# A change to a kernel

A Trainium2 kernel in Tile for eight cores. Each change is traced through the code before it is run; then its result is given, and at the end why.

## The inputs

From the reference program:

~~~python
kernel_name = 'mk_adj_preln_d4_adj_r2_39b4b2'
~~~

The reference program's inputs, by name, type and shape, before any split over the cores:

~~~text
x: bfloat16 [2048, 256]
adj: bfloat16 [2048, 2048]
L0_gnn_Wks: bfloat16 [8, 256, 64]
L0_gnn_Wqs: bfloat16 [8, 256, 64]
L0_gnn_Wvs: bfloat16 [8, 256, 64]
L0_gnn_Wo: bfloat16 [8, 64, 256]
L1_gnn_W: bfloat16 [256, 256]
L1_gnn_b: bfloat16 [256]
L2_gnn_W1: bfloat16 [128, 256]
L2_gnn_b1: bfloat16 [128]
L2_gnn_W2: bfloat16 [256, 128]
L2_gnn_b2: bfloat16 [256]
L3_gnn_W_node: bfloat16 [256, 256]
L3_gnn_b_node: bfloat16 [256]
L3_gnn_K: bfloat16 [4, 256, 256]
L3_gnn_A_self: bfloat16 [4, 256]
L3_gnn_A_neigh: bfloat16 [4, 256]
~~~

## The kernel

This version passes the check below.

~~~python
import math
import concourse.bass as bass
import concourse.tile as tile
from concourse import mybir
BF = mybir.dt.bfloat16
F32 = mybir.dt.float32
ALU = mybir.AluOpType
ACTF = mybir.ActivationFunctionType
GROUPS = [list(range(8))]
EPS = 1e-5
def input_shard_spec():
    eight = ("core_a", "core_b", "hbm")
    return {"x": (eight, None), "adj": (eight, None)}
def kernel(tc: tile.TileContext, ins: dict, outs: list) -> None:
    nc = tc.nc
    x, adj, out = ins["x"], ins["adj"], outs[0]
    E = mybir.EngineType
    with (
        tc.sbuf_pool(name="const", bufs=1) as cp,
        tc.sbuf_pool(name="work", bufs=3) as wp,
        tc.psum_pool(name="ps_s", bufs=2) as ps_s,
        tc.psum_pool(name="ps_o", bufs=1) as ps_o,
        tc.psum_pool(name="ps_p", bufs=2) as ps_p,
        tc.psum_pool(name="ps_x", bufs=1) as ps_x,
        tc.manual_schedule(engines={E.PE, E.Activation, E.DVE, E.Pool, E.SP}),
    ):
        pid = nc.vector.partition_id()
        own = [nc.vector.snap(pid * 256 + t * 128, min_val=0, max_val=7 * 256 + 128) for t in range(2)]
        own2 = [nc.vector.snap(pid * 2 + t, min_val=0, max_val=15) for t in range(2)]
        nc.scalar.preload_act_table_set("natural_log_exp_and_others")
        xo = cp.tile([128, 2, 256], BF, name="xo")
        nc.sync.dma_start(out=xo[:], in_=x.rearrange("(t p) f -> p t f", p=128))
        wk = cp.tile([128, 2, 8, 64], BF, name="wk")
        wv = cp.tile([128, 2, 8, 64], BF, name="wv")
        wq = cp.tile([128, 2, 8, 64], BF, name="wq")
        def load_w(w, name, h0, h1):
            for t in range(2):
                nc.sync.dma_start(out=w[:, t, h0:h1, :], in_=ins[name][h0:h1, t * 128:(t + 1) * 128, :].rearrange("h p k -> p h k"))
        an = [cp.tile([128, 2048], BF, name=f"an{t}") for t in range(2)]
        load_w(wk, "L0_gnn_Wks", 0, 4)
        nc.sync.dma_start(out=an[0][:], in_=adj[0:128, :])
        load_w(wq, "L0_gnn_Wqs", 0, 4)
        load_w(wv, "L0_gnn_Wvs", 0, 4)
        nc.sync.dma_start(out=an[1][:], in_=adj[128:256, :])
        def late_loads():
            load_w(wk, "L0_gnn_Wks", 4, 8)
            load_w(wv, "L0_gnn_Wvs", 4, 8)
            load_w(wq, "L0_gnn_Wqs", 4, 8)
            nc.sync.dma_start(out=wo[:], in_=ins["L0_gnn_Wo"].rearrange("h k o -> (h k) o").rearrange("(g p) o -> p g o", p=128))
            nc.sync.dma_start(out=w1l[:], in_=ins["L1_gnn_W"].rearrange("(t p) o -> p t o", p=128))
            nc.sync.dma_start(out=b1l[:], in_=ins["L1_gnn_b"][None, :])
            nc.sync.dma_start(out=w2a[:], in_=ins["L2_gnn_W1"][:, :])
            nc.sync.dma_start(out=b2a[:], in_=ins["L2_gnn_b1"][:, None])
            nc.sync.dma_start(out=w2b[:], in_=ins["L2_gnn_W2"].rearrange("(t p) k -> p t k", p=128))
            nc.sync.dma_start(out=b2b[:], in_=ins["L2_gnn_b2"][None, :])
            nc.sync.dma_start(out=wn[:], in_=ins["L3_gnn_W_node"].rearrange("(t p) o -> p t o", p=128))
            nc.sync.dma_start(out=bn[:], in_=ins["L3_gnn_b_node"].rearrange("(t p) -> p t", p=128), allow_slow_non_contiguous=True)
            nc.sync.dma_start(out=k3[:], in_=ins["L3_gnn_K"].rearrange("h (t p) f -> p h t f", p=128))
        wo = cp.tile([128, 4, 256], BF, name="wo")
        w1l = cp.tile([128, 2, 256], BF, name="w1l")
        b1l = cp.tile([1, 256], BF, name="b1l")
        w2a = cp.tile([128, 256], BF, name="w2a")
        b2a = cp.tile([128, 1], BF, name="b2a")
        w2b = cp.tile([128, 2, 128], BF, name="w2b")
        b2b = cp.tile([1, 256], BF, name="b2b")
        wn = cp.tile([128, 2, 256], BF, name="wn")
        bn = cp.tile([128, 2], BF, name="bn")
        k3 = cp.tile([128, 4, 2, 256], BF, name="k3")
        idf = cp.tile([128, 128], F32, name="idf")
        ident = cp.tile([128, 128], BF, name="ident")
        idx = cp.tile([128, 128], BF, name="idx")
        ones = cp.tile([128, 128], BF, name="ones")
        epst = cp.tile([128, 1], F32, name="epst")
        nc.vector.memset(idf[:], 1.0)
        nc.gpsimd.affine_select(out=idf[:], in_=idf[:], pattern=[[-1, 128]], compare_op=ALU.is_equal, fill=0.0, base=0, channel_multiplier=1)
        nc.vector.memset(epst[:], EPS)
        nc.vector.memset(ones[:], 1.0)
        qbd = [cp.tile([128, 512], BF, name=f"qbd{g}") for g in range(4)]
        myk = [cp.tile([128, 256], BF, name=f"myk{g}") for g in range(4)]
        myv = cp.tile([128, 4, 2, 2, 65], BF, name="myv")
        nc.gpsimd.memset(myv[:, :, :, :, 64:65], 1.0)
        nc.gpsimd.memset(qbd[0][:], 0.0)
        pwarm = ps_s.tile([128, 2, 512], F32, tag="s", name="pwarm")
        def warm(n, pool=None):
            pz = pool.tile([128, 512], F32, tag="p", name="pwarm2")[:] if pool else pwarm[:, 0, :]
            for _ in range(n):
                nc.tensor.matmul(pz, lhsT=ones[:], rhs=qz[:], start=True, stop=True)
        qz = cp.tile([128, 512], BF, name="qz")
        nc.vector.memset(qz[:], 0.0)
        warm(7)
        evk = [cp.tile([128, 8, 256], BF, name=f"evk{g}") for g in range(4)]
        evv = [cp.tile([128, 8, 2, 2, 65], BF, name=f"evv{g}") for g in range(4)]
        class LayerNorm:
            def __init__(self, src, dst, factor=None, root=True):
                self.src, self.dst, self.factor, self.root = src, dst, factor, root
                self.st, self.mv, self.lv, self.rs = ([wp.tile([128, n], F32, tag=f"{c}{t}", name=f"{c}{t}") for t in range(2)] for c, n in (("st", 6), ("mv", 2), ("lv", 1), ("rs", 1)))
                self.rl = [wp.tile([128, 256], BF, tag=f"rl{t}", name=f"rl{t}") for t in range(2)]
            def stats(self, t):
                nc.vector.bn_stats(self.st[t][:], self.src(t))
                nc.vector.bn_aggr(self.mv[t][:], self.st[t][:])
            def deviation(self, t):
                if self.root:
                    nc.scalar.activation(self.rs[t][:], self.mv[t][:, 1:2], ACTF.Abs_reciprocal_sqrt, bias=epst[:])
                else:
                    nc.scalar.activation(self.lv[t][:], self.mv[t][:, 1:2], ACTF.Ln, bias=epst[:])
                    nc.scalar.activation(self.rs[t][:], self.lv[t][:], ACTF.Exp, scale=-0.5)
            def center(self, t):
                nc.vector.tensor_scalar(self.rl[t][:], self.src(t), self.mv[t][:, 0:1], 0.0, ALU.subtract, ALU.max)
            def scale(self, t):
                if self.factor is None:
                    nc.vector.tensor_scalar(self.dst(t), self.rl[t][:], self.rs[t][:], None, ALU.mult)
                else:
                    nc.vector.tensor_scalar(self.dst(t), self.rl[t][:], self.rs[t][:], self.factor(t), ALU.mult, ALU.mult)
        hno = cp.tile([128, 2, 256], BF, name="hno")
        hto = [cp.tile([128, 2, 128], BF, name=f"hto{t}") for t in range(2)]
        ln = LayerNorm(lambda t: xo[:, t, :], lambda t: hno[:, t, :], root=False)
        ln.stats(0)
        ln.deviation(0)
        ln.center(0)
        nc.vector.tensor_copy(ident[:], idf[:])
        ln.scale(0)
        ln.stats(1)
        ln.deviation(1)
        ln.center(1)
        def transpose_h(t):
            pt = ps_p.tile([128, 2, 128], BF, tag="p", name="pt")
            for f in range(2):
                nc.tensor.transpose(pt[:, f, :], hno[:, t, f * 128:(f + 1) * 128], ident[:])
            (nc.scalar.copy if t == 0 else nc.vector.tensor_copy)(hto[t][:], pt[:])
        transpose_h(0)
        warm(3)
        ln.scale(1)
        transpose_h(1)
        nc.vector.tensor_scalar(idx[:], idf[:], math.exp(0.01), None, ALU.mult)
        def project_k(g, copy):
            pk = ps_p.tile([128, 2, 128], F32, tag="p", name="pk")
            for t in range(2):
                for f in range(2):
                    nc.tensor.matmul(pk[:, t, :], lhsT=wk[:, f, 2 * g:2 * g + 2, :], rhs=hto[t][:, f, :], start=f == 0, stop=f == 1)
            copy(myk[g][:], pk[:].rearrange("p t i -> p (t i)"))
        def project_q(g, copy, pool=ps_p, tag="p"):
            pq = pool.tile([128, 2, 128], F32, tag=tag, name="pq")
            for t in range(2):
                for f in range(2):
                    nc.tensor.matmul(pq[:, t, :], lhsT=wq[:, f, 2 * g:2 * g + 2, :], rhs=hto[t][:, f, :], start=f == 0, stop=f == 1)
            for h in range(2):
                dst = qbd[g][h * 64:h * 64 + 64, :]
                dst = dst.rearrange("p (t h q) -> p t h q", t=2, h=2)[:, :, h, :] if g == 3 else dst.rearrange("p (h t q) -> p h t q", t=2, h=2)[:, h]
                copy(dst, pq[h * 64:h * 64 + 64])
        def project_v(g, copy):
            pv = ps_p.tile([128, 2, 2, 64], F32, tag="p", name="pv")
            for t in range(2):
                for f in range(2):
                    nc.tensor.matmul(pv[:, t], lhsT=hto[t][:, f, :], rhs=wv[:, f, 2 * g:2 * g + 2, :], start=f == 0, stop=f == 1)
            copy(myv[:, g, :, :, 0:64], pv[:])
        at = cp.tile([128, 16, 256], BF, name="at")
        am = [cp.tile([128, 4, 256], BF, name=f"am{c}") for c in range(4)]
        anb = [cp.tile([128, 128], BF, name=f"anb{t}") for t in range(2)]
        def self_loops(t):
            blk = an[t][:, bass.ds(own[t], 128)]
            nc.vector.tensor_copy(anb[t][:], blk)
            nc.vector.tensor_tensor(blk, anb[t][:], idx[:], ALU.max)
        st_pa = {}
        def adj_t(m):
            pool, tag = (ps_o, "o") if m == 0 else (ps_x, "x") if m % 4 else (ps_p, "p")
            pa = pool.tile([128, 2, 256], BF, tag=tag, name="pa")
            for j in range(2):
                for t in range(2):
                    nc.tensor.transpose(pa[:, j, t * 128:(t + 1) * 128], an[t][:, (m + j) * 128:(m + j + 1) * 128], ident[:])
            nc.vector.tensor_copy(am[m // 4][:, m % 4:m % 4 + 2, :], pa[:])
            nc.gpsimd.tensor_copy(at[:, m:m + 2, :], am[m // 4][:, m % 4:m % 4 + 2, :])
        def own_block():
            pa = ps_p.tile([128, 2, 128], BF, tag="p", name="pb")
            for t in range(2):
                nc.tensor.transpose(pa[:, t, :], anb[t][:], ident[:])
            for t in range(2):
                nc.vector.tensor_copy(at[:, bass.ds(own2[t], 1), t * 128:(t + 1) * 128], pa[:, t:t + 1, :])
        dg = cp.tile([128, 2], F32, name="dg")
        ri = cp.tile([128, 2], F32, name="ri")
        ide = cp.tile([128, 2], F32, name="ide")
        z = cp.tile([128, 2], F32, name="z")
        zb = cp.tile([128, 256], BF, name="zb")
        a3 = cp.tile([128, 16, 256], BF, name="a3")
        bb1 = cp.tile([128, 256], F32, name="bb1")
        w12 = cp.tile([128, 2, 256], BF, name="w12")
        b12 = cp.tile([128, 256], F32, name="b12")
        wnt = cp.tile([128, 2, 256], BF, name="wnt")
        w3 = cp.tile([128, 2, 256], BF, name="w3")
        b3 = cp.tile([128, 256], F32, name="b3")
        rsm = cp.tile([128, 2], F32, name="rsm")
        rnz = cp.tile([128, 2], F32, name="rnz")
        de = cp.tile([128, 2], F32, name="de")
        zd = cp.tile([128, 2, 128], BF, name="zd")
        w2bt = cp.tile([128, 256], BF, name="w2bt")
        b2r = cp.tile([128, 128], BF, name="b2r")
        bnr = cp.tile([128, 2, 128], BF, name="bnr")
        tri = cp.tile([128, 8, 256], BF, name="tri")
        trj = cp.tile([128, 16, 128], BF, name="trj")
        def row_sums(lvl):
            n = 8 >> lvl
            src = at if lvl == 0 else tri
            nc.gpsimd.tensor_tensor(tri[:, 0:n, :], src[:, 0:n, :], src[:, n:2 * n, :], ALU.add)
        def column_sums(lvl):
            n = 128 >> lvl
            src = at if lvl == 0 else trj
            nc.gpsimd.tensor_tensor(trj[:, :, 0:n], src[:, :, 0:n], src[:, :, n:2 * n], ALU.add)
        def degrees1():
            pd = ps_p.tile([128, 2], F32, tag="p", name="pd")
            for t in range(2):
                nc.tensor.matmul(pd[:, t:t + 1], lhsT=tri[:, 0, t * 128:(t + 1) * 128], rhs=ones[:, 0:1], start=t == 0, stop=True, skip_group_check=True)
            nc.vector.tensor_copy(dg[:], pd[:])
        def degrees2():
            nc.vector.tensor_scalar(rnz[:], dg[:], 1.0, 0.0, ALU.add, ALU.not_equal)
            nc.vector.tensor_scalar(rsm[:], dg[:], 1.0, 1e-30, ALU.add, ALU.max)
            nc.gpsimd.memset(ri[:], -0.5)
            nc.gpsimd.tensor_tensor(ri[:], rsm[:], ri[:], ALU.pow)
            nc.gpsimd.tensor_tensor(ri[:], ri[:], rnz[:], ALU.mult)
        def degrees3():
            nc.vector.tensor_scalar(z[:], dg[:], 0.0, None, ALU.is_equal)
            nc.vector.scalar_tensor_tensor(de[:], z[:], 2048.0, dg[:], ALU.mult, ALU.add)
            nc.vector.reciprocal(ide[:], de[:])
            for t in range(2):
                nc.vector.tensor_scalar(zd[:, t, :], ident[:], z[:, t:t + 1], None, ALU.mult)
        def degrees4():
            pz = ps_p.tile([128, 2, 128], F32, tag="p", name="pz")
            for t in range(2):
                nc.tensor.matmul(pz[:, t, :], lhsT=ones[:], rhs=zd[:, t, :], start=True, stop=True)
            nc.vector.tensor_copy(zb[:], pz[:].rearrange("p t i -> p (t i)"))
        def add_z(m0, m1):
            for m in range(m0, m1, 2):
                nc.gpsimd.tensor_tensor(a3[:, m:m + 2, :], at[:, m:m + 2, :], zb[:].unsqueeze(1).to_broadcast([128, 2, 256]), ALU.add)
        def weights1():
            pb = ps_p.tile([128, 256], F32, tag="p", name="pb1")
            nc.tensor.matmul(pb[:], lhsT=ones[0:1, :], rhs=b1l[:], start=True, stop=True)
            nc.scalar.copy(bb1[:], pb[:])
        def weights2a():
            pw = ps_p.tile([128, 256], BF, tag="p", name="pw")
            for t in range(2):
                nc.tensor.transpose(pw[:, t * 128:(t + 1) * 128], w2b[:, t, :], ident[:])
            nc.scalar.copy(w2bt[:], pw[:])
        def weights2b():
            pw2 = ps_p.tile([128, 2, 256], F32, tag="p", name="pw2")
            for f in range(2):
                nc.tensor.matmul(pw2[:, f, :], lhsT=w2a[:, f * 128:(f + 1) * 128], rhs=w2bt[:], start=True, stop=True)
            nc.scalar.copy(w12[:], pw2[:])
        def weights2c():
            pb2 = ps_p.tile([128, 256], F32, tag="p", name="pb2")
            nc.tensor.matmul(pb2[:], lhsT=b2r[:], rhs=w2bt[:], start=True, stop=False)
            nc.tensor.matmul(pb2[:], lhsT=ones[0:1, :], rhs=b2b[:], start=False, stop=True)
            nc.scalar.copy(b12[:], pb2[:])
        def weights3a():
            pwn = ps_s.tile([128, 2, 256], BF, tag="s", name="pwn")
            for t in range(2):
                for f in range(2):
                    nc.tensor.transpose(pwn[:, f, t * 128:(t + 1) * 128], wn[:, t, f * 128:(f + 1) * 128], ident[:])
            nc.scalar.copy(wnt[:], pwn[:])
        def weights3b(a):
            pw3 = ps_s.tile([128, 256], F32, tag="s", name="pw3")
            for h in range(4):
                for d in range(2):
                    nc.tensor.matmul(pw3[:], lhsT=wnt[:, d, a * 128:(a + 1) * 128], rhs=k3[:, h, d, :], start=h + d == 0, stop=h == 3 and d == 1)
            nc.scalar.mul(w3[:, a, :], pw3[:], 0.25)
        def weights3c():
            pb3 = ps_s.tile([128, 256], F32, tag="s", name="pb3")
            for h in range(4):
                for d in range(2):
                    nc.tensor.matmul(pb3[:], lhsT=bnr[:, d, :], rhs=k3[:, h, d, :], start=h + d == 0, stop=h == 3 and d == 1)
            nc.scalar.mul(b3[:], pb3[:], 0.25)
        st_e, st_s, st_po, st_on = {}, {}, {}, {}
        x1 = cp.tile([128, 2, 256], F32, name="x1")
        px = {}
        def scores(k):
            s = st_s[k] = ps_s.tile([128, 2, 512], F32, tag="s", name="s")
            if k < 24:
                g, c = divmod(k, 8)
                for i in range(2):
                    nc.tensor.matmul(s[:, i, :], lhsT=evk[g][:, c, i * 128:(i + 1) * 128], rhs=qbd[g][:], start=True, stop=True)
            else:
                t, c = divmod(k - 24, 4)
                for m in range(4):
                    nc.tensor.matmul(
                        s[:, m // 2, m % 2 * 256:m % 2 * 256 + 256], lhsT=evk[3][:, 2 * c + m // 2, m % 2 * 128:m % 2 * 128 + 128],
                        rhs=qbd[3][:, t * 256:t * 256 + 256], start=m % 2 == 0, stop=True, skip_group_check=True)
        def expo(k):
            e = st_e[k] = wp.tile([128, 1024], BF, tag="e", name="e", bufs=6)
            nc.scalar.activation(e[:], st_s.pop(k)[:].rearrange("p m q -> p (m q)"), ACTF.Exp, scale=0.125)
        def mask(k):
            e = st_e[k]
            if k < 24:
                e = e[:].rearrange("p (m h q) -> p m h q", m=2, h=2)
                a = am[k % 8 // 2][:, 2 * (k % 2):2 * (k % 2) + 2, :].unsqueeze(2).to_broadcast([128, 2, 2, 256])
            else:
                t, c = divmod(k - 24, 4)
                e = e[:].rearrange("p (m h q) -> p m h q", m=4, h=2)
                a = am[c][:, :, t * 128:t * 128 + 128].unsqueeze(2).to_broadcast([128, 4, 2, 128])
            nc.vector.tensor_tensor(e, e, a, ALU.mult)
        def values(k):
            if k < 24:
                g, c = divmod(k, 8)
                if c == 0:
                    st_po[g] = ps_o.tile([128, 2, 2, 65], F32, tag="o", name="po")
                po, e = st_po[g], st_e.pop(k)[:].rearrange("p (m h q) -> p m h q", m=2, h=2)
                for i in range(2):
                    for t in range(2):
                        for hh in range(2):
                            nc.tensor.matmul(
                                po[:, t, hh, :], lhsT=e[:, i, hh, t * 128:(t + 1) * 128], rhs=evv[g][:, c, i, hh, :],
                                start=c + i + t + hh == 0, stop=c == 7 and i == 1, skip_group_check=True)
            else:
                t, c = divmod(k - 24, 4)
                if c == 0:
                    st_po[3 + t] = ps_o.tile([128, 2, 65], F32, tag="o", name="po")
                po, e = st_po[3 + t], st_e.pop(k)[:].rearrange("p (m h q) -> p m h q", m=4, h=2)
                for m in range(4):
                    for hh in range(2):
                        nc.tensor.matmul(
                            po[:, hh, :], lhsT=e[:, m, hh, :], rhs=evv[3][:, 2 * c + m // 2, m % 2, hh, :],
                            start=c + m + hh == 0, stop=c == 3 and m == 3, skip_group_check=True)
        def normalize(g):
            po = st_po.pop(g)
            if g < 3:
                po = po[:].rearrange("p t h k -> p (t h) k")
            else:
                po = po[:]
            n = 4 if g < 3 else 2
            rec = rec_all[:, 4 * g:4 * g + 4] if g < 3 else rec_all[:, 6 + 2 * g:8 + 2 * g]
            on = st_on[g] = wp.tile([128, n, 64], BF, tag="on", name="on")
            nc.vector.reciprocal(rec, po[:, :, 64])
            nc.vector.tensor_tensor(on[:], po[:, :, 0:64], rec.unsqueeze(2).to_broadcast([128, n, 64]), ALU.mult)
        st_ot = {}
        rec_all = cp.tile([128, 16], F32, name="rec_all")
        okc = cp.tile([128, 16], F32, name="okc")
        okf = cp.tile([128, 16], BF, name="okf")
        okn = cp.tile([128, 1], BF, name="okn")
        oki = cp.tile([1, 1], mybir.dt.int32, name="oki")
        def safe_sums():
            nc.vector.tensor_scalar(okc[:], rec_all[:], 1e-18, 1e25, ALU.max, ALU.min)
            nc.vector.scalar_tensor_tensor(okf[:], okc[:], 1.0, rec_all[:], ALU.mult, ALU.is_equal, accum_out=okn[:])
            pk = ps_o.tile([1, 1], F32, tag="o", name="pok")
            nc.tensor.matmul(pk[:], lhsT=okn[:], rhs=ones[:, 0:1], start=True, stop=True)
            nc.scalar.copy(oki[:], pk[:])
        def exact_attention():
            bias = cp.tile([128, 2048], F32, name="xbias")
            sc = cp.tile([128, 2048], F32, name="xsc")
            pr = cp.tile([128, 2048], BF, name="xpr")
            prt = cp.tile([128, 16, 128], BF, name="xprt")
            mx = cp.tile([128, 1], F32, name="xmx")
            xrec = cp.tile([128, 1], F32, name="xrec")
            xon = cp.tile([128, 4, 2, 64], BF, name="xon")
            xot = cp.tile([128, 4, 128], BF, name="xot")
            for t in range(2):
                nc.vector.tensor_scalar(bias[:], an[t][:], 0.0, 1.0, ALU.not_equal, ALU.subtract)
                nc.vector.tensor_scalar(bias[:], bias[:], 1e16, None, ALU.mult)
                diag = bias[:, bass.ds(own[t], 128)]
                nc.vector.scalar_tensor_tensor(diag, idf[:], 0.01, diag, ALU.mult, ALU.add)
                for g in range(4):
                    for hh in range(2):
                        c0 = t * 256 + hh * 128 if g == 3 else hh * 256 + t * 128
                        for j in range(2):
                            s = ps_s.tile([128, 2, 512], F32, tag="s", name="xs")
                            for i in range(2):
                                c = 4 * j + 2 * i
                                nc.tensor.matmul(s[:, i, :], lhsT=qbd[g][:, c0:c0 + 128], rhs=evk[g][:, c:c + 2, :], start=True, stop=True)
                            nc.vector.scalar_tensor_tensor(
                                sc[:, j * 1024:j * 1024 + 1024], s[:].rearrange("p m q -> p (m q)"), 0.125, bias[:, j * 1024:j * 1024 + 1024], ALU.mult, ALU.add)
                        nc.vector.tensor_reduce(mx[:], sc[:], mybir.AxisListType.X, ALU.max)
                        nc.vector.tensor_scalar(mx[:], mx[:], -1.0, None, ALU.mult)
                        nc.scalar.activation(pr[:], sc[:], ACTF.Exp, bias=mx[:])
                        for j in range(2):
                            pp = ps_p.tile([128, 8, 128], BF, tag="p", name="xpp")
                            for i in range(8):
                                m = 8 * j + i
                                nc.tensor.transpose(pp[:, i, :], pr[:, m * 128:m * 128 + 128], ident[:])
                            nc.vector.tensor_copy(prt[:, 8 * j:8 * j + 8, :], pp[:])
                        po = ps_o.tile([128, 65], F32, tag="o", name="xpo")
                        for m in range(16):
                            nc.tensor.matmul(po[:], lhsT=prt[:, m, :], rhs=evv[g][:, m // 2, m % 2, hh, :], start=m == 0, stop=m == 15)
                        nc.vector.reciprocal(xrec[:], po[:, 64:65])
                        nc.vector.tensor_scalar(xon[:, g, hh, :], po[:, 0:64], xrec[:], None, ALU.mult)
                pt = ps_p.tile([128, 4, 128], BF, tag="p", name="xpt")
                for g in range(4):
                    nc.tensor.transpose(pt[:, g, :], xon[:, g].rearrange("p a b -> p (a b)"), ident[:])
                nc.vector.tensor_copy(xot[:], pt[:])
                nc.tensor.matmul(px[0][:, t, :], lhsT=ident[:], rhs=xo[:, t, :], start=t == 0, stop=False, skip_group_check=True)
                for g in range(4):
                    nc.tensor.matmul(px[0][:, t, :], lhsT=xot[:, g, :], rhs=wo[:, g, :], start=False, stop=g == 3, skip_group_check=True)
            nc.scalar.preload_act_table_set("abs_reciprocal_sqrt_and_small")
            ln.stats(0)
            ln.deviation(0)
            ln.center(0)
            ln.scale(0)
        def transpose_o(g):
            on = st_on.pop(g)
            n = 2 if g < 3 else 1
            pt = ps_p.tile([128, n, 128], BF, tag="p", name="pot")
            ot = st_ot[g] = wp.tile([128, n, 128], BF, tag="ot", name="ot")
            for i in range(n):
                nc.tensor.transpose(pt[:, i, :], on[:, 2 * i:2 * i + 2].rearrange("p a b -> p (a b)"), ident[:])
            nc.vector.tensor_copy(ot[:], pt[:])
        def project_o(g):
            ot = st_ot.pop(g)
            if g == 0:
                px[0] = ps_x.tile([128, 2, 256], F32, tag="x", name="px0")
                for t in range(2):
                    nc.tensor.matmul(px[0][:, t, :], lhsT=ident[:], rhs=xo[:, t, :], start=t == 0, stop=False, skip_group_check=True)
            for i, t in enumerate(range(2) if g < 3 else [g - 3]):
                nc.tensor.matmul(px[0][:, t, :], lhsT=ot[:, i, :], rhs=wo[:, min(g, 3), :], start=False, stop=g >= 3, skip_group_check=True)
        cc = tc.collective(replica_groups=GROUPS, shared_outs=[e[:] for e in evk + evv], sems=8)
        cc0 = cc
        cc = cc0.__enter__()
        incs = {}
        def send_k(g):
            incs[2 * g] = cc.remote_dma_broadcast_einops(evk[g][:], myk[g][:], remote_sem=cc.sems[2 * g], repeat="R p f -> S p R f")
        def send_v(g):
            incs[2 * g + 1] = cc.remote_dma_broadcast_einops(
                evv[g][:].rearrange("p r t h k -> p r (t h k)"), myv[:, g].rearrange("p t h k -> p (t h k)"),
                remote_sem=cc.sems[2 * g + 1], repeat="R p f -> S p R f")
        def receive(n, dst):
            cc.wait_inc(cc.sems[n], incs[n], acquire=[dst[:]])
        def next_k(g):
            project_k(g, nc.vector.tensor_copy)
            send_k(g)
        def next_v(g):
            project_v(g, nc.vector.tensor_copy)
            send_v(g)
        self_loops(0)
        project_k(0, nc.vector.tensor_copy)
        send_k(0)
        project_q(0, nc.scalar.copy, ps_x, "x")
        project_v(0, nc.scalar.copy)
        send_v(0)
        for g in range(1, 4):
            nc.gpsimd.memset(qbd[g][:], 0.0)
        next_k(1)
        project_v(1, nc.scalar.copy)
        send_v(1)
        nc.vector.memset(wk[0:1, 0, 4, 0:1], 0.0)
        late_loads()
        self_loops(1)
        adj_t(0)
        project_q(1, nc.scalar.copy)
        adj_t(2)
        def unit(f, *a):
            return lambda: f(*a)
        side = {
            **{i - 1: unit(adj_t, 2 * i) for i in range(2, 8)},
            7: own_block,
            8: unit(next_k, 2), 9: unit(next_v, 2), 11: unit(project_q, 2, nc.vector.tensor_copy),
            13: unit(next_k, 3), 14: unit(next_v, 3), 16: unit(project_q, 3, nc.vector.tensor_copy),
            20: degrees1, 21: degrees2,
        }
        pool_side = {**{7 + i: unit(row_sums, i) for i in range(4)}, **{11 + i: unit(column_sums, i) for i in range(8)}}
        receive(0, evk[0])
        scores(0)
        scores(1)
        receive(1, evv[0])
        def values_at(v):
            if v < 8:
                return v + (3, 3, 3, 3, 3, 2, 2, 2)[v]
            if v < 24:
                return v + (4, 3, 3, 2, 2, 2, 2, 2)[v % 8]
            return v + (3, 2, 2, 1, 2, 1, 1, 1)[v - 24]
        ln = LayerNorm(lambda t: px[0][:, t, :], lambda t: mine[0][t][:, 0:256])
        W = [265, 256, 256]
        ev = [[cp.tile([128, 8, W[l]], BF, name=f"ev{l}{t}") for t in range(2)] for l in range(3)]
        mine = [[cp.tile([128, W[l]], BF, name=f"mine{l}{t}") for t in range(2)] for l in range(3)]
        fin = [cp.tile([128, 8, 256], BF, name=f"fin{t}") for t in range(2)]
        def extras():
            nc.gpsimd.tensor_copy(b2r[:], b2a[:].to_broadcast([128, 128]))
            nc.gpsimd.tensor_copy(bnr[:], bn[:].unsqueeze(2).to_broadcast([128, 2, 128]))
            for t in range(2):
                nc.gpsimd.tensor_copy(mine[0][t][:, 256:257], ri[:, t:t + 1])
                nc.gpsimd.tensor_copy(mine[0][t][:, 257:265], trj[:, t * 8:t * 8 + 8, 0])
        side[22] = extras
        for k in range(32):
            expo(k)
            if k + 2 < 32:
                if (k + 2) % 8 == 0:
                    receive(2 * ((k + 2) // 8), evk[(k + 2) // 8])
                    receive(2 * ((k + 2) // 8) + 1, evv[(k + 2) // 8])
                scores(k + 2)
            mask(k)
            for v in range(32):
                if values_at(v) == k:
                    values(v)
            for g in range(3):
                if k == 8 * g + 9:
                    normalize(g)
                elif k == 8 * g + (11 if g < 2 else 10):
                    transpose_o(g)
                elif k == 8 * g + (12 if g < 2 else 11):
                    project_o(g)
            if k == 28:
                normalize(3)
            elif k == 29:
                transpose_o(3)
            elif k == 30:
                project_o(3)
            if k in side:
                side[k]()
            if k in pool_side:
                pool_side[k]()
        nc.scalar.preload_act_table_set("abs_reciprocal_sqrt_and_small")
        ln.stats(0)
        ln.center(0)
        weights1()
        weights2a()
        ln.deviation(0)
        values(31)
        ln.scale(0)
        normalize(4)
        weights2b()
        transpose_o(4)
        safe_sums()
        weights2c()
        project_o(4)
        safe = nc.values_load(oki[0:1, 0:1], engines=[E.PE, E.Activation, E.DVE], min_val=0, max_val=2048)
        with tc.If(safe < 2048, preferred_fallthrough_block=False):
            exact_attention()
        ln.stats(1)
        ln.deviation(1)
        ln.center(1)
        ln.scale(1)
        nc.vector.tensor_copy(x1[:], px[0][:])
        cc0.__exit__(None, None, None)
        call = cp.tile([128, 16], F32, name="call")
        icd = cp.tile([128, 2], F32, name="icd")
        rdc = cp.tile([128, 2], F32, name="rdc")
        ci = cp.tile([128, 2], F32, name="ci")
        xs = [x1] + [cp.tile([128, 2, 256], BF if l == 2 else F32, name=f"xn{l}") for l in range(3)]
        def exchange(dst, src, before=lambda t: None):
            with tc.collective(replica_groups=GROUPS, shared_outs=[d[:] for d in dst], sems=2) as cc:
                incs = []
                for t in range(2):
                    before(t)
                    incs.append(cc.remote_dma_broadcast_einops(dst[t][:], src(t), remote_sem=cc.sems[t], repeat="R p f -> S p R f"))
                for t in range(2):
                    cc.wait_inc(cc.sems[t], incs[t], acquire=[dst[t][:]])
        exchange(ev[0], lambda t: mine[0][t][:])
        for l in range(3):
            am_l = a3 if l == 2 else at
            xc, xn = xs[l], xs[l + 1]
            xb = cp.tile([128, 2, 256], F32, name=f"xb{l}")
            if l == 0:
                warm(2, ps_p)
                degrees3()
            elif l == 1:
                nc.vector.tensor_tensor(ci[:], pc[:], ri[:], ALU.add)
                nc.vector.tensor_tensor(ci[:], ci[:], ri[:], ALU.mult)
                add_z(8, 16)
                for i in range(2):
                    nc.vector.scalar_tensor_tensor(xb[:, i, :], b12[:], ci[:, i:i + 1], xc[:, i, :], ALU.mult, ALU.add)
            else:
                weights3c()
            pf = [
                [ps_s.tile([128, 128], F32, tag="s", name="pf") for f in range(2)],
                [ps_x.tile([128, 128], F32, tag="x", name="pf"), ps_o.tile([128, 128], F32, tag="o", name="pf")]]
            if l == 1:
                for i in range(2):
                    for f in range(2):
                        nc.tensor.matmul(pf[i][f][:], lhsT=mine[l][i][:, f * 128:(f + 1) * 128], rhs=ident[:], start=True, stop=False, skip_group_check=True)
            def aggregate(t, i, f):
                for r in range(8):
                    nc.tensor.matmul(
                        pf[i][f][:], lhsT=ev[l][t][:, r, f * 128:(f + 1) * 128], rhs=am_l[:, 2 * r + t, i * 128:(i + 1) * 128],
                        start=t + r == 0 and l != 1, stop=t == 1 and r == 7, skip_group_check=True)
            ah = [[wp.tile([128, 128], BF, tag=f"ah{i}{f}", name="ah") for f in range(2)] for i in range(2)]
            py = {}
            w = (w1l, w12, w3)[l]
            def project(i, f):
                if f == 0:
                    py[i] = ps_p.tile([128, 256], F32, tag="p", name="py")
                nc.tensor.matmul(py[i][:], lhsT=ah[i][f][:], rhs=w[:, f, :], start=f == 0, stop=f == 1)
            for i in range(2):
                for f in range(2):
                    aggregate(0, i, f)
            if l == 0:
                for h in range(2):
                    nc.vector.tensor_reduce(call[:, h * 8:h * 8 + 8], ev[l][h][:, :, 257:265].rearrange("p r c -> p c r"), mybir.AxisListType.X, ALU.add)
                nc.vector.reciprocal(icd[:], call[:, bass.ds(own2[0], 2)])
                nc.vector.tensor_tensor(rdc[:], dg[:], icd[:], ALU.mult)
                for i in range(2):
                    nc.vector.scalar_tensor_tensor(xb[:, i, :], bb1[:], rdc[:, i:i + 1], xc[:, i, :], ALU.mult, ALU.add)
                degrees4()
                add_z(0, 8)
            aggregate(1, 0, 0)
            nc.vector.tensor_copy(ah[0][0][:], pf[0][0][:])
            aggregate(1, 0, 1)
            nc.scalar.copy(ah[0][1][:], pf[0][1][:])
            aggregate(1, 1, 0)
            project(0, 0)
            project(0, 1)
            nc.vector.tensor_copy(ah[1][0][:], pf[1][0][:])
            aggregate(1, 1, 1)
            nc.scalar.copy(ah[1][1][:], pf[1][1][:])
            project(1, 0)
            project(1, 1)
            if l == 0:
                pc = ps_o.tile([128, 2], F32, tag="o", name="pc")
                for t in range(2):
                    for m in range(16):
                        nc.tensor.matmul(pc[:, t:t + 1], lhsT=at[:, m, t * 128:(t + 1) * 128], rhs=ev[l][m % 2][:, m // 2, 256:257], start=m == 0, stop=m == 15, skip_group_check=True)
            def new_x(t):
                if l < 2:
                    nc.vector.scalar_tensor_tensor(xn[:, t, :], py[t][:], (icd, ri)[l][:, t:t + 1], xb[:, t, :], ALU.mult, ALU.add)
                else:
                    nc.vector.scalar_tensor_tensor(xb[:, t, :], py[t][:], ide[:, t:t + 1], b3[:], ALU.mult, ALU.add)
                    nc.vector.scalar_tensor_tensor(xn[:, t, :], xb[:, t, :], 0.0, xc[:, t, :], ALU.max, ALU.add)
            if l == 2:
                exchange(fin, lambda t: xn[:, t, :], new_x)
                break
            ln = LayerNorm(lambda t: xn[:, t, :], lambda t: mine[l + 1][t][:], (lambda t: ri[:, t:t + 1]) if l == 0 else None)
            def normalized(t):
                if t == 0:
                    new_x(0)
                    ln.stats(0)
                    ln.deviation(0)
                    ln.center(0)
                    ln.scale(0)
                    if l == 0:
                        weights3a()
                    new_x(1)
                    ln.stats(1)
                    ln.deviation(1)
                    ln.center(1)
                    weights3b(l)
                    ln.scale(1)
            exchange(ev[l + 1], lambda t: mine[l + 1][t][:], normalized)
        outr = out.rearrange("(r t p) f -> t p r f", p=128, t=2)
        for t in range(2):
            nc.sync.dma_start(out=outr[t], in_=fin[t][:])
~~~

## The check

Each version is built for the chip and then run in the instruction-level simulator with its race detector on. The run must end, and the outputs must be finite and agree with the reference within bounds. A version can fail by a data race, a semaphore race, a deadlock, NaN or inf, wrong values, a read of memory that it has not written, or a refusal by the build. The simulator fills memory that was never written with NaN and refuses most reads of bytes that still belong to an earlier tile. Tile gives a tile its slot at its first write; tiles of one tag take their slots in the order in which the code first writes them, while other ready work may be reordered; a deadlock over slots is found when the kernel is built.

## Change 1, to the kernel above

~~~diff
--- before.py
+++ after.py
@@ -332,11 +332,15 @@
         okc = cp.tile([128, 16], F32, name="okc")
         okf = cp.tile([128, 16], BF, name="okf")
         okn = cp.tile([128, 1], BF, name="okn")
+        okt = cp.tile([128, 1], F32, name="okt")
         oki = cp.tile([1, 1], mybir.dt.int32, name="oki")
         def safe_sums():
             nc.vector.tensor_scalar(okc[:], rec_all[:], 1e-18, 1e25, ALU.max, ALU.min)
-            nc.vector.scalar_tensor_tensor(okf[:], okc[:], 1.0, rec_all[:], ALU.mult, ALU.is_equal, accum_out=okn[:])
-            pk = ps_o.tile([1, 1], F32, tag="o", name="pok")
+            nc.vector.scalar_tensor_tensor(okf[:], okc[:], 1.0, rec_all[:], ALU.mult, ALU.is_equal, accum_out=mine[0][1][:, 265:266])
+        def all_safe_sums():
+            nc.vector.tensor_reduce(okt[:], ev[0][1][:, :, 265:266].rearrange("p r c -> p c r"), mybir.AxisListType.X, ALU.add)
+            nc.vector.tensor_copy(okn[:], okt[:])
+            pk = ps_p.tile([1, 1], F32, tag="p", name="pok")
             nc.tensor.matmul(pk[:], lhsT=okn[:], rhs=ones[:, 0:1], start=True, stop=True)
             nc.scalar.copy(oki[:], pk[:])
         def exact_attention():
@@ -348,6 +352,7 @@
             xrec = cp.tile([128, 1], F32, name="xrec")
             xon = cp.tile([128, 4, 2, 64], BF, name="xon")
             xot = cp.tile([128, 4, 128], BF, name="xot")
+            pxx = ps_x.tile([128, 2, 256], F32, tag="x", name="xpx")
             for t in range(2):
                 nc.vector.tensor_scalar(bias[:], an[t][:], 0.0, 1.0, ALU.not_equal, ALU.subtract)
                 nc.vector.tensor_scalar(bias[:], bias[:], 1e16, None, ALU.mult)
@@ -381,14 +386,17 @@
                 for g in range(4):
                     nc.tensor.transpose(pt[:, g, :], xon[:, g].rearrange("p a b -> p (a b)"), ident[:])
                 nc.vector.tensor_copy(xot[:], pt[:])
-                nc.tensor.matmul(px[0][:, t, :], lhsT=ident[:], rhs=xo[:, t, :], start=t == 0, stop=False, skip_group_check=True)
+                nc.tensor.matmul(pxx[:, t, :], lhsT=ident[:], rhs=xo[:, t, :], start=t == 0, stop=False, skip_group_check=True)
                 for g in range(4):
-                    nc.tensor.matmul(px[0][:, t, :], lhsT=xot[:, g, :], rhs=wo[:, g, :], start=False, stop=g == 3, skip_group_check=True)
+                    nc.tensor.matmul(pxx[:, t, :], lhsT=xot[:, g, :], rhs=wo[:, g, :], start=False, stop=g == 3, skip_group_check=True)
             nc.scalar.preload_act_table_set("abs_reciprocal_sqrt_and_small")
-            ln.stats(0)
-            ln.deviation(0)
-            ln.center(0)
-            ln.scale(0)
+            xln = LayerNorm(lambda t: pxx[:, t, :], lambda t: mine[0][t][:, 0:256])
+            for t in range(2):
+                xln.stats(t)
+                xln.deviation(t)
+                xln.center(t)
+                xln.scale(t)
+            nc.vector.tensor_copy(x1[:], pxx[:])
         def transpose_o(g):
             on = st_on.pop(g)
             n = 2 if g < 3 else 1
@@ -461,7 +469,7 @@
                 return v + (4, 3, 3, 2, 2, 2, 2, 2)[v % 8]
             return v + (3, 2, 2, 1, 2, 1, 1, 1)[v - 24]
         ln = LayerNorm(lambda t: px[0][:, t, :], lambda t: mine[0][t][:, 0:256])
-        W = [265, 256, 256]
+        W = [266, 256, 256]
         ev = [[cp.tile([128, 8, W[l]], BF, name=f"ev{l}{t}") for t in range(2)] for l in range(3)]
         mine = [[cp.tile([128, W[l]], BF, name=f"mine{l}{t}") for t in range(2)] for l in range(3)]
         fin = [cp.tile([128, 8, 256], BF, name=f"fin{t}") for t in range(2)]
@@ -514,9 +522,6 @@
         safe_sums()
         weights2c()
         project_o(4)
-        safe = nc.values_load(oki[0:1, 0:1], engines=[E.PE, E.Activation, E.DVE], min_val=0, max_val=2048)
-        with tc.If(safe < 2048, preferred_fallthrough_block=False):
-            exact_attention()
         ln.stats(1)
         ln.deviation(1)
         ln.center(1)
@@ -536,96 +541,111 @@
                     incs.append(cc.remote_dma_broadcast_einops(dst[t][:], src(t), remote_sem=cc.sems[t], repeat="R p f -> S p R f"))
                 for t in range(2):
                     cc.wait_inc(cc.sems[t], incs[t], acquire=[dst[t][:]])
-        exchange(ev[0], lambda t: mine[0][t][:])
-        for l in range(3):
-            am_l = a3 if l == 2 else at
-            xc, xn = xs[l], xs[l + 1]
-            xb = cp.tile([128, 2, 256], F32, name=f"xb{l}")
-            if l == 0:
-                warm(2, ps_p)
-                degrees3()
-            elif l == 1:
-                nc.vector.tensor_tensor(ci[:], pc[:], ri[:], ALU.add)
-                nc.vector.tensor_tensor(ci[:], ci[:], ri[:], ALU.mult)
-                add_z(8, 16)
-                for i in range(2):
-                    nc.vector.scalar_tensor_tensor(xb[:, i, :], b12[:], ci[:, i:i + 1], xc[:, i, :], ALU.mult, ALU.add)
-            else:
-                weights3c()
-            pf = [
-                [ps_s.tile([128, 128], F32, tag="s", name="pf") for f in range(2)],
-                [ps_x.tile([128, 128], F32, tag="x", name="pf"), ps_o.tile([128, 128], F32, tag="o", name="pf")]]
-            if l == 1:
+        xbs = [cp.tile([128, 2, 256], F32, name=f"xb{l}") for l in range(3)]
+        def layers(first):
+            pcs = {}
+            exchange(ev[0], lambda t: mine[0][t][:])
+            for l in range(3):
+                am_l = a3 if l == 2 else at
+                xc, xn = xs[l], xs[l + 1]
+                xb = xbs[l]
+                if l == 0 and first:
+                    warm(2, ps_p)
+                    degrees3()
+                elif l == 1:
+                    nc.vector.tensor_tensor(ci[:], pcs[0][:], ri[:], ALU.add)
+                    nc.vector.tensor_tensor(ci[:], ci[:], ri[:], ALU.mult)
+                    if first:
+                        add_z(8, 16)
+                    for i in range(2):
+                        nc.vector.scalar_tensor_tensor(xb[:, i, :], b12[:], ci[:, i:i + 1], xc[:, i, :], ALU.mult, ALU.add)
+                elif first:
+                    weights3c()
+                pf = [
+                    [ps_s.tile([128, 128], F32, tag="s", name="pf") for f in range(2)],
+                    [ps_x.tile([128, 128], F32, tag="x", name="pf"), ps_o.tile([128, 128], F32, tag="o", name="pf")]]
+                if l == 1:
+                    for i in range(2):
+                        for f in range(2):
+                            nc.tensor.matmul(pf[i][f][:], lhsT=mine[l][i][:, f * 128:(f + 1) * 128], rhs=ident[:], start=True, stop=False, skip_group_check=True)
+                def aggregate(t, i, f):
+                    for r in range(8):
+                        nc.tensor.matmul(
+                            pf[i][f][:], lhsT=ev[l][t][:, r, f * 128:(f + 1) * 128], rhs=am_l[:, 2 * r + t, i * 128:(i + 1) * 128],
+                            start=t + r == 0 and l != 1, stop=t == 1 and r == 7, skip_group_check=True)
+                ah = [[wp.tile([128, 128], BF, tag=f"ah{i}{f}", name="ah") for f in range(2)] for i in range(2)]
+                py = {}
+                w = (w1l, w12, w3)[l]
+                def project(i, f):
+                    if f == 0:
+                        py[i] = ps_p.tile([128, 256], F32, tag="p", name="py")
+                    nc.tensor.matmul(py[i][:], lhsT=ah[i][f][:], rhs=w[:, f, :], start=f == 0, stop=f == 1)
                 for i in range(2):
                     for f in range(2):
-                        nc.tensor.matmul(pf[i][f][:], lhsT=mine[l][i][:, f * 128:(f + 1) * 128], rhs=ident[:], start=True, stop=False, skip_group_check=True)
-            def aggregate(t, i, f):
-                for r in range(8):
-                    nc.tensor.matmul(
-                        pf[i][f][:], lhsT=ev[l][t][:, r, f * 128:(f + 1) * 128], rhs=am_l[:, 2 * r + t, i * 128:(i + 1) * 128],
-                        start=t + r == 0 and l != 1, stop=t == 1 and r == 7, skip_group_check=True)
-            ah = [[wp.tile([128, 128], BF, tag=f"ah{i}{f}", name="ah") for f in range(2)] for i in range(2)]
-            py = {}
-            w = (w1l, w12, w3)[l]
-            def project(i, f):
-                if f == 0:
-                    py[i] = ps_p.tile([128, 256], F32, tag="p", name="py")
-                nc.tensor.matmul(py[i][:], lhsT=ah[i][f][:], rhs=w[:, f, :], start=f == 0, stop=f == 1)
-            for i in range(2):
-                for f in range(2):
-                    aggregate(0, i, f)
-            if l == 0:
-                for h in range(2):
-                    nc.vector.tensor_reduce(call[:, h * 8:h * 8 + 8], ev[l][h][:, :, 257:265].rearrange("p r c -> p c r"), mybir.AxisListType.X, ALU.add)
-                nc.vector.reciprocal(icd[:], call[:, bass.ds(own2[0], 2)])
-                nc.vector.tensor_tensor(rdc[:], dg[:], icd[:], ALU.mult)
-                for i in range(2):
-                    nc.vector.scalar_tensor_tensor(xb[:, i, :], bb1[:], rdc[:, i:i + 1], xc[:, i, :], ALU.mult, ALU.add)
-                degrees4()
-                add_z(0, 8)
-            aggregate(1, 0, 0)
-            nc.vector.tensor_copy(ah[0][0][:], pf[0][0][:])
-            aggregate(1, 0, 1)
-            nc.scalar.copy(ah[0][1][:], pf[0][1][:])
-            aggregate(1, 1, 0)
-            project(0, 0)
-            project(0, 1)
-            nc.vector.tensor_copy(ah[1][0][:], pf[1][0][:])
-            aggregate(1, 1, 1)
-            nc.scalar.copy(ah[1][1][:], pf[1][1][:])
-            project(1, 0)
-            project(1, 1)
-            if l == 0:
-                pc = ps_o.tile([128, 2], F32, tag="o", name="pc")
-                for t in range(2):
-                    for m in range(16):
-                        nc.tensor.matmul(pc[:, t:t + 1], lhsT=at[:, m, t * 128:(t + 1) * 128], rhs=ev[l][m % 2][:, m // 2, 256:257], start=m == 0, stop=m == 15, skip_group_check=True)
-            def new_x(t):
-                if l < 2:
-                    nc.vector.scalar_tensor_tensor(xn[:, t, :], py[t][:], (icd, ri)[l][:, t:t + 1], xb[:, t, :], ALU.mult, ALU.add)
-                else:
-                    nc.vector.scalar_tensor_tensor(xb[:, t, :], py[t][:], ide[:, t:t + 1], b3[:], ALU.mult, ALU.add)
-                    nc.vector.scalar_tensor_tensor(xn[:, t, :], xb[:, t, :], 0.0, xc[:, t, :], ALU.max, ALU.add)
-            if l == 2:
-                exchange(fin, lambda t: xn[:, t, :], new_x)
-                break
-            ln = LayerNorm(lambda t: xn[:, t, :], lambda t: mine[l + 1][t][:], (lambda t: ri[:, t:t + 1]) if l == 0 else None)
-            def normalized(t):
-                if t == 0:
-                    new_x(0)
-                    ln.stats(0)
-                    ln.deviation(0)
-                    ln.center(0)
-                    ln.scale(0)
-                    if l == 0:
-                        weights3a()
-                    new_x(1)
-                    ln.stats(1)
-                    ln.deviation(1)
-                    ln.center(1)
-                    weights3b(l)
-                    ln.scale(1)
-            exchange(ev[l + 1], lambda t: mine[l + 1][t][:], normalized)
+                        aggregate(0, i, f)
+                if l == 0:
+                    for h in range(2):
+                        nc.vector.tensor_reduce(call[:, h * 8:h * 8 + 8], ev[l][h][:, :, 257:265].rearrange("p r c -> p c r"), mybir.AxisListType.X, ALU.add)
+                    nc.vector.reciprocal(icd[:], call[:, bass.ds(own2[0], 2)])
+                    nc.vector.tensor_tensor(rdc[:], dg[:], icd[:], ALU.mult)
+                    for i in range(2):
+                        nc.vector.scalar_tensor_tensor(xb[:, i, :], bb1[:], rdc[:, i:i + 1], xc[:, i, :], ALU.mult, ALU.add)
+                    if first:
+                        degrees4()
+                        add_z(0, 8)
+                aggregate(1, 0, 0)
+                nc.vector.tensor_copy(ah[0][0][:], pf[0][0][:])
+                aggregate(1, 0, 1)
+                nc.scalar.copy(ah[0][1][:], pf[0][1][:])
+                aggregate(1, 1, 0)
+                project(0, 0)
+                project(0, 1)
+                nc.vector.tensor_copy(ah[1][0][:], pf[1][0][:])
+                aggregate(1, 1, 1)
+                nc.scalar.copy(ah[1][1][:], pf[1][1][:])
+                project(1, 0)
+                project(1, 1)
+                if l == 0:
+                    pc = pcs[0] = ps_o.tile([128, 2], F32, tag="o", name="pc")
+                    for t in range(2):
+                        for m in range(16):
+                            nc.tensor.matmul(pc[:, t:t + 1], lhsT=at[:, m, t * 128:(t + 1) * 128], rhs=ev[l][m % 2][:, m // 2, 256:257], start=m == 0, stop=m == 15, skip_group_check=True)
+                def new_x(t):
+                    if l < 2:
+                        nc.vector.scalar_tensor_tensor(xn[:, t, :], py[t][:], (icd, ri)[l][:, t:t + 1], xb[:, t, :], ALU.mult, ALU.add)
+                    else:
+                        nc.vector.scalar_tensor_tensor(xb[:, t, :], py[t][:], ide[:, t:t + 1], b3[:], ALU.mult, ALU.add)
+                        nc.vector.scalar_tensor_tensor(xn[:, t, :], xb[:, t, :], 0.0, xc[:, t, :], ALU.max, ALU.add)
+                if l == 2:
+                    exchange(fin, lambda t: xn[:, t, :], new_x)
+                    return
+                ln = LayerNorm(lambda t: xn[:, t, :], lambda t: mine[l + 1][t][:], (lambda t: ri[:, t:t + 1]) if l == 0 else None)
+                def normalized(t):
+                    if t == 0:
+                        new_x(0)
+                        ln.stats(0)
+                        ln.deviation(0)
+                        ln.center(0)
+                        ln.scale(0)
+                        if l == 0 and first:
+                            all_safe_sums()
+                            weights3a()
+                        new_x(1)
+                        ln.stats(1)
+                        ln.deviation(1)
+                        ln.center(1)
+                        if first:
+                            weights3b(l)
+                        ln.scale(1)
+                exchange(ev[l + 1], lambda t: mine[l + 1][t][:], normalized)
         outr = out.rearrange("(r t p) f -> t p r f", p=128, t=2)
-        for t in range(2):
-            nc.sync.dma_start(out=outr[t], in_=fin[t][:])
+        def store(engine):
+            for t in range(2):
+                engine.dma_start(out=outr[t], in_=fin[t][:])
+        layers(True)
+        safe = nc.values_load(oki[0:1, 0:1], engines=[E.PE, E.Activation, E.DVE, E.Pool, E.SP], min_val=0, max_val=16384)
+        store(nc.sync)
+        with tc.If(safe < 16384):
+            exact_attention()
+            layers(False)
+            store(nc.scalar)
~~~

### Trace

1. The diff, hunk by hunk.
   - `safe_sums`: `accum_out` moves from `okn` to `mine[0][1][:, 265:266]`. `pok` leaves `ps_o` for tag "p" of `ps_p`. New `all_safe_sums` reads column 265 of `ev[0][1]` into new `okt`, then `okn`, `pok`, `oki`.
   - `exact_attention`: accumulates into a new `pxx` (tag "x") instead of `px[0]`, normalizes both row tiles with `xln`, and writes `x1`.
   - `W` becomes `[266, 256, 256]`, so both `mine[0][t]` and both `ev[0][t]` widen.
   - The early `values_load` and `tc.If` are removed.
   - The layer loop becomes `layers(first)`, with `xbs` and `pcs`. The load of `oki` and the `If` come after the first pass and cover `exact_attention`, four more exchanges and a second store.

2. Space. Does the growth still fit? Padded to 32 B, `mine[0][t]` goes from 530 to 532 B (544 either way) and `ev[0][t]` from 4240 to 4256 B (4256 either way). Only `okt` adds 32 B.
   - The const pool before: 69248 through `evv`, 115520 through `oki`, 142208 with the exact-attention tiles, 167104 with `ev`, 170240 with `mine`, 178432 with `fin`, 189856 with the small tiles, `xn` and `xb`.
   - The work pool: `e` 12288, statistics 768, `rl` 3072, `on` 1536, `ot` 1536, `ah` 3072, which is 22272.
   - The total is 212128, and 212160 with `okt`. The Trainium skill's SBUF page gives about 208 KiB usable, 212992. The sum fits by some hundreds of bytes.

3. The new accumulator output. `okf` takes 16 flags per partition and the sum goes to a bf16 column, as it went to the bf16 `okn`. A count up to 16 is exact. The address is 530 B into the row, a multiple of 2. Eight cores sum to 128 in F32 `okt`, exact again in bf16 `okn`. The matmul over 128 partitions gives 16384 in F32, which matches `max_val=16384` and `safe < 16384`. All 16 columns of `rec_all` are written: 0..11 for g < 3, 12..13 for g = 3, 14..15 for g = 4, with `normalize(4)` ahead of `safe_sums()`. This closes.

4. PSUM slots of tag "p". In layer 0 `py[0]` and `py[1]` hold both slots when `pok` is first written. Can it get one? `new_x(0)` reads `py[0]` and stands before `all_safe_sums()` on VectorE, so `py[0]`'s slot frees. The `pok` matmul waits for `okn`, produced by VectorE work that needs no later PE instruction. `nc.scalar.copy(oki[:], pk[:])` frees the slot. Layer 1's first `py` takes the slot of the old `py[1]`, freed by `new_x(1)`, and its second takes `pok`'s. No cycle appears. `ps_o` loses a user: `po` of g = 4 is freed by `normalize(4)`, and `pf[1][1]` follows.

5. The removed `If`. `ln.stats(1)` now directly follows `project_o(4)`. It reads `px[0][:, 1, :]`, written by that matmul, and this is a tracked read after write. `x1` is copied from `px[0]` afterwards. `pcs[0]` carries `pc` from layer 0 to the `ci` computation of layer 1, before layer 1's `pf` needs `ps_o`. The passing order is preserved.

6. The late `If`. Could cores disagree about the branch? Each sums the same eight received columns of `ev[0][1]`, so every core loads the same value. On ordinary drawn inputs the reciprocals lie within 1e-18..1e25, so the value should be 16384 and the branch is skipped. Whether the builder accepts collectives within `tc.If` is not shown by the printed lines. `pxx` takes tag "x" after layer 2's `pf[1][0]` has been copied out, and is itself freed before the second `layers`. `ln` is no longer read in `exact_attention`, so the local `ln` of `layers` causes no clash.

7. The widened rows. Who writes each column of `mine[0][t]` before `exchange(ev[0], lambda t: mine[0][t][:])`?
   - Columns 0..255: `ln.scale(0)` and `ln.scale(1)` through `mine[0][t][:, 0:256]`, for both t.
   - Column 256: `extras`, from `ri[:, t:t + 1]`, for both t.
   - Columns 257..264: `extras`, `mine[0][t][:, 257:265]`, for both t.
   - Column 265: `safe_sums`, `mine[0][1][:, 265:266]`, for t = 1 only.
   
   The comprehension `cp.tile([128, W[l]], BF, name=f"mine{l}{t}") for t in range(2)` gives t = 0 the width 266 too. Is there a memset or another writer of `mine[0][0][:, 265]`? No printed line writes it: no memset names `mine`, and `xln` writes only 0:256, later and inside the branch.

8. Does anything read that column? The first trip of `exchange` has t = 0 and sends `src(0)`, which is `mine[0][0][:]`, all 266 columns. The broadcast reads 2 bytes in each of 128 partitions that were never written, on every core, before any aggregation. In the old code W was 265 and columns 0..264 were all covered, so the fault is new.

9. Could the stray column be harmless? On the receiving side `ev[0][0][:, :, 265]` holds the copied bytes. The aggregates read columns 0..255, `pc` reads 256:257, `call` reads 257:265, and `all_safe_sums` reads 265 only of `ev[0][1]`. No arithmetic uses it, so the outputs would not carry a NaN. The read by the DMA is nevertheless a read of unwritten memory, which the check lists as a failure by itself. The only escape is a simulator that lets a plain copy carry the fill value unnoticed.

10. Remaining places. The first `store(nc.sync)` runs after `layers(True)`, and `fin` is acquired in the last exchange. The second store, from ScalarE, lies in the skipped branch. `xbs[2]` is written by `new_x` before being read at l = 2. `weights3c` still runs at l = 2 on the first pass. These close.

11. Weighing. The read of `mine[0][0][:, 265]` by the first layer exchange is certain on every schedule and comes before the new `If` matters at run time. A refusal of collectives in the branch is possible but unsupported by any line. The forecast is a read of never-written memory at the first trip of `exchange(ev[0], ...)`, with a pass left only if the copy of an unused column goes unchecked.

Verdict before the run: it reads memory that it has not written, or goes out of bounds (chance of passing: 17 in 100).

### Result

The version read memory that it had not written, or went out of bounds.

~~~text
concourse.bass_interp.WorkerFailure: Worker process crashed during simulation: 1 (exit code 1), 2 (exit code 1), 4 (exit code 1), 5 (exit code 1), 7 (exit code 1), 8 (exit code 1)
Worker 1 raised RuntimeError: Attempt to read data for sbuf tensor mine00_360 (id: 107) accessed memory that's partially uninitialized
(The other workers' errors are in this exception's `raised`, and on stderr.)
~~~

## Trying a fix

Steps 7 and 8 found this fault: worker 1's `mine00_360` is `mine[0][0]`, whose column 265 nobody writes before the first broadcast. `W = [266, 256, 256]` exposed it. A repair can write that column; `extras` already fills 256..264. Layers 1 and 2 write all 256 columns.

~~~diff
--- before.py
+++ after.py
@@ -480,4 +480,5 @@
                 nc.gpsimd.tensor_copy(mine[0][t][:, 256:257], ri[:, t:t + 1])
                 nc.gpsimd.tensor_copy(mine[0][t][:, 257:265], trj[:, t * 8:t * 8 + 8, 0])
+            nc.gpsimd.memset(mine[0][0][:, 265:266], 0.0)
         side[22] = extras
         for k in range(32):
~~~

`extras` runs at k = 22, ahead of `exchange(ev[0], ...)`, so all 266 columns of both sent tiles are written, and the flag in `mine[0][1]` stays untouched. The memset takes no new space and no semaphore named in the code. The build was evidently accepted, since the failure came in simulation. The remaining risk is a later fault that this one hid: the four exchanges under the late `If`. A pass is more likely than not. Chance of passing: 76 in 100.

The patched version passed the check.

The run confirms that writing `mine[0][0][:, 265:266]` is enough for this check; the patched version was not run on a chip. The patch cures the unwritten read and keeps the whole change. The feared faults in the slot of `pok` and in building the exchanges under the late `If` did not appear. The pass does not establish what that arm computes if taken.

## Why change 1 failed

The check lists a read of never-written memory as a failure by itself, so a whole-row send with `repeat=`, as here, needs a writer for every column, whether or not a receiver uses it. Before the change, width 265 gave every column one.

On a chip the stale bytes would land in column 265 of `ev[0][0]`, which nothing reads. By the code, only the checker objects (not run on a chip).

The trace in hindsight. Steps 7 and 8 decided it: the writers of each column, then the whole-row send at t = 0. The recount agrees: 212160 bytes fit in about 208 KiB, column 265 starts at byte 530, and 128 times 128 gives 16384.

Step 9 left open whether a plain copy of an unused column goes unchecked; the message settles that it does not. Step 6 left open whether the builder accepts collectives within `tc.If`; the failing version got as far as simulation, and the patched version passed. The value of `safe` is not printed, so that the branch was skipped rests on the expected size of the reciprocals; no run shown establishes what the arm computes.

To carry over. When a row sent whole is widened for a value that only one of several sibling tiles receives, list the writer of every column in each sibling before the first send.
